# A change to a kernel

A Trainium2 kernel in raw Bass. Each change is traced through the code before it is run; then its result is given, and at the end why.

## The inputs

The reference program's inputs, by name, type and shape:

~~~text
L0_attn_hidden_states: float32 [2, 1024, 256]
L0_attn_Wq: float32 [2048, 256]
L0_attn_Wk: float32 [2048, 256]
L0_attn_Wv: float32 [2048, 256]
L0_attn_conv_q: float32 [2048, 4]
L0_attn_conv_k: float32 [2048, 4]
L0_attn_conv_v: float32 [2048, 4]
L0_attn_A_log: float32 [16]
L0_attn_dt_bias: float32 [2048]
L0_attn_Wsv: float32 [128, 128]
L0_attn_Wb1: float32 [32, 3]
L0_attn_bb1: float32 [32]
L0_attn_Wb2: float32 [1, 32]
L0_attn_bb2: float32 [1]
L0_attn_Wa1: float32 [32, 3]
L0_attn_ba1: float32 [32]
L0_attn_Wa2: float32 [1, 32]
L0_attn_ba2: float32 [1]
L0_attn_Wg1: float32 [128, 256]
L0_attn_Wg2: float32 [2048, 128]
L0_attn_bg2: float32 [2048]
L0_attn_norm_w: float32 [128]
L0_attn_Wo: float32 [256, 2048]
L0_ffn_w1: float32 [704, 256]
L0_ffn_w2: float32 [704, 256]
L0_ffn_w3: float32 [256, 704]
L1_attn_Wq: float32 [2048, 256]
L1_attn_Wk: float32 [512, 256]
L1_attn_Wv: float32 [512, 256]
L1_attn_Wo: float32 [256, 2048]
L1_attn_bo: float32 [256]
L1_ffn_w_gate_up: float32 [2048, 256]
L1_ffn_w_down: float32 [256, 1024]
L2_attn_wq: float32 [256, 256]
L2_attn_bq: float32 [256]
L2_attn_wk: float32 [256, 32]
L2_attn_bk: float32 [32]
L2_attn_wv: float32 [256, 32]
L2_attn_bv: float32 [32]
L2_attn_wo: float32 [256, 256]
L2_attn_bo: float32 [256]
L2_ffn_gate_weight: float32 [16, 256]
L2_ffn_fc_up_blocks_scale: float32 [16, 16, 128]
L2_ffn_fc_up_global_scale: float32 [1]
L2_ffn_fc_down_blocks_scale: float32 [16, 8, 256]
L2_ffn_fc_down_global_scale: float32 [1]
L2_ffn_fc_up_qweights: int32 [16, 256, 128]
L2_ffn_fc_down_qweights: int32 [16, 128, 256]
L3_attn_qkv_w: float32 [6144, 256]
L3_attn_out_w: float32 [256, 2048]
L3_attn_gate_w: float32 [2048, 256]
L3_attn_norm_w: float32 [2048]
L3_ffn_router_w: float32 [8, 256]
L3_ffn_w_gate: float32 [8, 256, 176]
L3_ffn_w_up: float32 [8, 256, 176]
L3_ffn_w_down: float32 [8, 176, 256]
L3_ffn_sw_gate: float32 [256, 704]
L3_ffn_sw_up: float32 [256, 704]
L3_ffn_sw_down: float32 [704, 256]
L3_ffn_shared_gate_w: float32 [256]
~~~

## The kernel

This version passes the check below. Parts that the changes do not touch are left out, as marked.

~~~python
from contextlib import ExitStack
import math
import numpy as np
import concourse.bass as bass
from concourse import mybir
ALU = mybir.AluOpType
ACT = mybir.ActivationFunctionType
F32 = mybir.dt.float32
I32 = mybir.dt.int32
AX = mybir.AxisListType.X
ds = bass.ds
P = 128
B, S, D = 2, 1024, 256
# ... lines 14 to 16 left out
NG = B * S // GRP
class Resident:
    pass
class Chain:
    def __init__(self, eng, sem, base):
        self.eng, self.sem, self.base, self.n, self.at = eng, sem, base, 0, {}
# ... lines 23 to 31 left out
    def link(self, instruction):
        self.need(self.did(instruction))
# ... lines 34 to 38 left out
def stage_semaphores(nc, c, prefix):
    held = []
    def sem(name):
        held.append(nc.alloc_semaphore(prefix + name))
        return held[-1]
# ... lines 44 to 48 left out
def store_output(nc, T, out):
    with nc.semaphore("stored") as stored, nc.Block() as block:
# ... lines 51 to 63 left out
TINY = 1e-10
W_Q, W_K, W_V, W_CONV, W_DT, W_A, W_BG = 0, 256, 512, 768, 780, 781, 782
W_O, W_G2, W_END = 783, 1039, 1167
def unit(t, off):
    return t - off if 0 <= t - off < NU0 else None
def delta_attention(nc, T, ins):
    with ExitStack() as c:
        sb = lambda n, s: c.enter_context(nc.sbuf_tensor("d_" + n, s, F32))
        sem = stage_semaphores(nc, c, "d_")
# ... lines 73 to 84 left out
        qkv = sb("qkv", [P, 3, 3, GRP])
# ... lines 86 to 100 left out
        TB, TT, Tm = sb("TB", [P, 2, P]), sb("TT", [P, 2, GRP]), sb("Tm", [P, GRP // 2])
        Xs = sb("Xs", [P, GRP // 2])
        khat, R, Dl = sb("khat", [P, GRP]), sb("R", [P, GRP]), sb("Dl", [P, GRP])
        St = sb("St", [P, 2, P])
        osq, og = sb("osq", [P, GRP]), sb("og", [P, 2, GRP])
        LAG = 4
        ms, rr = sb("ms", [P, NC]), sb("rr", [P, NC])
        psum = lambda n, s: c.enter_context(nc.psum_tensor("d_" + n, s, F32))
        fr = psum("fr", [P, 4, GRP])
        lpd, xy, ca, co = psum("lpd", [P, GRP]), psum("xy", [P, GRP]), psum("ca", [P, GRP]), psum("co", [P, GRP])
        tot_at = [2 * GRP - (2 * GRP >> lv) for lv in range(LV + 1)]
        xn, sq = T.f0w.rearrange("p a b -> p (a b)")[:, 0:NT * D].rearrange("p (t d) -> p t d", d=D), vtok[:].rearrange("p a (b d) -> p a b d", d=D)
        sq = sq.rearrange("p (g a) b d -> p g (a b) d", g=2)
        mean, var, rstd = sb("mean", [P, NG, NC]), sb("var", [P, NG, NC]), sb("rstd", [P, NG, NC])
        x_loaded = [sem(f"x_loaded{g}") for g in range(NG)]
        centred, squared, var_ready, rstd_ready = sem("centred"), sem("squared"), sem("var_ready"), sem("rstd_ready")
        xn_ready, turned, copied, filled = sem("xn_ready"), sem("turned"), sem("copied"), sem("filled")
        ORDER = [0, 2, 1, 3]
        turn_into = lambda i: ((lpd, xy), (ca, co))[i % 2]
        group = lambda t, g: t[:, g * NC:(g + 1) * NC]
        const_loaded, consts_set, tail_set = sem("const_loaded"), sem("consts_set"), sem("tail_set")
        loaded = [sem("loaded0"), sem("loaded1")]
# ... lines 123 to 129 stand in the diff
        beta_exp, rb_ready, al_mm, z_ready, rb_mm, mz_ready = sem("beta_exp"), sem("rb_ready"), sem("al_mm"), sem("z_ready"), sem("rb_mm"), sem("mz_ready")
        ez_ready, sp_ready, w_exp, w_ready, kq1_ready, dg_mm = sem("ez_ready"), sem("sp_ready"), sem("w_exp"), sem("w_ready"), sem("kq1_ready"), sem("dg_mm")
        diag_ready, out_spread, tt5_ready, tt6_ready, kh_mm, s0_ready = sem("diag_ready"), sem("out_spread"), sem("tt5_ready"), sem("tt6_ready"), sem("kh_mm"), sem("s0_ready")
        tg_mm, osq_ready, og_ready, ss_mm, ms_ready, ms_last = sem("tg_mm"), sem("osq_ready"), sem("og_ready"), sem("ss_mm"), sem("ms_ready"), sem("ms_last")
        rr_ready, yo_mm = sem("rr_ready"), sem("yo_mm")
        conv_k = {i: sem(f"conv_k_{i}") for i in (2,)}
        conv_q = {i: sem(f"conv_q_{i}") for i in (2,)}
        conv_v = {i: sem(f"conv_v_{i}") for i in (2,)}
        ezs_ready = {i: sem(f"ezs_ready_{i}") for i in (0, 2)}
        p_mm = {i: sem(f"p_mm_{i}") for i in (0, 1, 2, 3, 4, 5, 6)}
        masked = {i: sem(f"masked_{i}") for i in (0, 1, 2, 3, 4, 6)}
        scaled_kF = {i: sem(f"scaled_kF_{i}") for i in (0, 2, 4, 5, 6)}
        scaled_kq = {i: sem(f"scaled_kq_{i}") for i in (1, 3)}
        x_mm = {i: sem(f"x_mm_{i}") for i in (1, 2, 3, 4, 5, 6)}
        xs_ready = {i: sem(f"xs_ready_{i}") for i in (1, 2, 3, 4, 5, 6)}
        y_mm = {i: sem(f"y_mm_{i}") for i in (1, 2, 3, 4, 5)}
        tm_ready = {i: sem(f"tm_ready_{i}") for i in (2, 3, 4)}
        yt_mm = {i: sem(f"yt_mm_{i}") for i in (5, 6)}
        w_mm = {i: sem(f"w_mm_{i}") for i in (0, 1, 2, 3)}
        r_ready = {i: sem(f"r_ready_{i}") for i in (0, 1, 2, 3)}
        dl_mm = {i: sem(f"dl_mm_{i}") for i in (0, 1, 2, 3)}
# ... lines 151 to 172 left out
        TURNS = NU0 + 7
        with nc.Block() as block:
            @block.sync
            def _(sp):
# ... lines 177 to 193 left out
                for i in range(F0):
                    sp.dma_start(T.f0w[:, i], ins["f0w"][i]).then_inc(next_loaded, 16)
            @block.tensor
            def _(pe):
# ... lines 198 to 239 left out
                for t in range(TURNS):
# ... lines 241 to 347 left out
                    if (u := unit(t, 4)) is not None:
                        pe.wait_ge(kq1_ready, u + 1)
                        products(u, 0).then_inc(p_mm[0], 1)
                        for j in range(NC):
                            for r in range(NB):
                                last = nc.tensor.matmul(fr[band(r), 2, j * BW:(j + 1) * BW], kF[:, u % 2, blk(j, r)], qkv[:, u % 3, 0, blk(j, r)],
# ... lines 354 to 390 left out
                        pe.wait_ge(masked[1], u + 1)
                        in_blocks(0, low_b(1), Tb(1), range(NB), 0, 0).then_inc(x_mm[1], 1)
                    if (u := unit(t, 5)) is not None:
                        pe.wait_ge(r_ready[1], u + 1)
                        nc.tensor.matmul(ca[:, 0:P], TT[:, u % 2, ch_(1)], R[:, ch_(1)], start=True, stop=True).then_inc(dl_mm[1], 1)
                    if (u := unit(t, 4)) is not None:
                        pe.wait_ge(xs_ready[1], u + 1)
                        in_blocks(P, Xb, Tb(0), range(NB), 0, 0).then_inc(y_mm[1], 1)
                    if (u := unit(t, 2)) is not None:
                        if u == 0:
                            turn_group(2)
                            turn_group(3)
                            pe.wait_ge(const_loaded, 112)
                            pe.wait_ge(copied, KD * NG)
                            for i, bank in enumerate((lpd, xy, ca, co)):
                                for kd in range(KD):
                                    nc.tensor.matmul(bank[:], wg1[:, kd], T.xnT[:, kd, i * GRP:(i + 1) * GRP], start=(kd == 0), stop=(kd == KD - 1))
                    if (u := unit(t, 4)) is not None:
                        pe.wait_ge(scaled_kq[1], u + 1)
                        products(u, 2).then_inc(p_mm[2], 1)
                    if (u := unit(t, 5)) is not None:
# ... lines 412 to 425 stand in the diff
                    if (u := unit(t, 4)) is not None:
                        pe.wait_ge(masked[2], u + 1)
                        in_blocks(0, low_b(2), Tb(1), range(NB), 0, 0).then_inc(x_mm[2], 1)
                        pe.wait_ge(scaled_kF[2], u + 1)
                        products(u, 3).then_inc(p_mm[3], 1)
                    if (u := unit(t, 5)) is not None:
                        nc.tensor.matmul(co[:, ch_(1)], Dl[:, ch_(1)], MA[:, 2 + u % 2, ch_(1)], start=False, stop=True)
                        pe.wait_ge(r_ready[2], u + 1)
                        nc.tensor.matmul(ca[:, 0:P], TT[:, u % 2, ch_(2)], R[:, ch_(2)], start=True, stop=True).then_inc(dl_mm[2], 1)
                        nc.tensor.matmul(co[:, ch_(2)], St[:, u % 2], kq[:, u % 2, 1, ch_(2)], start=True, stop=False)
                    if (u := unit(t, 3)) is not None:
                        pe.wait_ge(a1_ready, u + 1)
                        for j in range(NC):
                            last = nc.tensor.transpose(fr[:, 1, ch_(j)], a1[:, j:j + 1].to_broadcast([P, P]), T.ident[:])
                        last.then_inc(al_mm, 1)
                    if (u := unit(t, 5)) is not None:
                        pe.wait_ge(dl_ready[2], u + 1)
                        nc.tensor.matmul(ca[:, 0:P], khat[:, ch_(2)], Dl[:, ch_(2)], start=True, stop=True).then_inc(s_mm[2], 1)
                    if t == TURNS - 2:
                        pe.wait_ge(next_summed, 1)
                        nc.tensor.matmul(fr[:, 0, 0:3], T.ones[:], T.f0sums[:, F0], start=True, stop=True).then_inc(next_mm, 1)
            @block.scalar
            def _(act):
# ... lines 449 to 458 left out
                square_group(1)
                spread_group(0)
                for t in range(TURNS):
                    if (u := unit(t, 4)) is not None:
                        if u >= 2:
                            act.wait_ge(og_ready, u - 1)
                        act.wait_ge(tg_mm, u + 1)
                        nc.scalar.activation(tg[:, u % 2], fr[:, 1, :], ACT.Tanh, bias=bgh[:, head(u) % 2], scale=0.5)
                    if (u := unit(t, 2)) is not None:
                        if u >= 2:
                            act.wait_ge(early_added, n_second(u))
                        if first(u):
                            act.wait_ge(conv_q[2], u + 1)
                        nc.scalar.activation(qkv[:, u % 3], qkv[:, u % 3], ACT.Silu).then_inc(silu, 1)
                    if (u := unit(t, 4)) is not None:
                        act.wait_ge(x_mm[1], u + 1)
                        nc.scalar.activation(Xs[:, 0:P], xy[:, 0:P], ACT.Copy).then_inc(xs_ready[1], 1)
                    if (u := unit(t, 5)) is not None:
                        act.wait_ge(dl_mm[1], u + 1)
                        nc.scalar.activation(Dl[:, ch_(1)], ca[:, 0:P], ACT.Copy).then_inc(dl_ready[1], 1)
                    if (u := unit(t, 3)) is not None:
# ... lines 480 to 492 stand in the diff
                        nc.scalar.activation(Xs[:, 0:P], xy[:, 0:P], ACT.Copy).then_inc(xs_ready[2], 1)
                    if (u := unit(t, 5)) is not None:
                        act.wait_ge(dl_mm[2], u + 1)
                        nc.scalar.activation(Dl[:, ch_(2)], ca[:, 0:P], ACT.Copy).then_inc(dl_ready[2], 1)
                    if (u := unit(t, 2)) is not None:
                        ch.after("err_sq", u)
                        nc.scalar.activation(sqs[:, 5], sqs[:, 5], ACT.Abs)
                        act.wait_ge(cross_ready, u + 1)
                        nc.scalar.activation(sqs[:, 2], fr[:, 3, :], ACT.Square).then_inc(vh_sq, 1)
                        if u < 2:
                            act.wait_ge(vt_mm, u + 1)
                        nc.scalar.activation(vtok[:, u % 4], fr[:, 0, :], ACT.Copy)
                    if (u := unit(t, 0)) is not None:
                        if u % 4 == 0:
                            act.wait_ge(*w_loaded(u))
                            nc.scalar.activation(negA[:, head(u) % 2], w_of(u)[:, W_A:W_A + 1], ACT.Exp)
                    if (u := unit(t, 3)) is not None:
                        act.wait_ge(z_ready, u + 1)
                        ch.did(nc.scalar.activation(ez[:], z[:], ACT.Abs, bias=w_of(u)[:, W_DT:W_DT + 1]), "ez_abs", u)
                    if (u := unit(t, 1)) is not None:
                        if u % 4 == 0:
# ... lines 514 to 547 left out
                    if (u := unit(t, 1)) is not None:
                        if u == 2:
                            act.wait_ge(proj_k, u + 1)
                        nc.scalar.activation(qkv[:, u % 3, 1], fr[:, 0, :], ACT.Copy, scale=tap(u, 1, 3)).then_inc(evac_k, 1)
# ... lines 552 to 573 left out
                    if (u := unit(t, 1)) is not None:
                        if u == 2:
                            act.wait_ge(proj_v, u + 1)
                        nc.scalar.activation(qkv[:, u % 3, 2], fr[:, 1, :], ACT.Copy, scale=tap(u, 2, 3)).then_inc(evac_v, 1)
# ... lines 578 to 598 left out
                    if (u := unit(t, 1)) is not None:
                        if u < 3:
                            act.wait_ge(proj_q, u + 1)
                        nc.scalar.activation(qkv[:, u % 3, 0], fr[:, 0, :], ACT.Copy, scale=tap(u, 0, 3)).then_inc(evac_q, 1)
# ... lines 603 to 619 left out
            def _(pool):
# ... lines 621 to 629 left out
                ch.link(nc.gpsimd.memset(pick[:], 0.0))
# ... lines 631 to 652 left out
                for t in range(TURNS):
# ... lines 654 to 683 left out
                    if (u := unit(t, 1)) is not None:
# ... lines 685 to 689 left out
                        pool.wait_ge(sums_ready, u + 1)
# ... lines 691 to 698 left out
                    if (u := unit(t, 2)) is not None:
                        pool.wait_ge(w_ready, u + 1)
                        nc.gpsimd.tensor_tensor(kq[:, u % 2, 0], qkv[:, u % 3, 1], tot[:, u % 2, 0:GRP], ALU.mult)
# ... lines 702 to 710 left out
                    if (u := unit(t, 5)) is not None:
# ... lines 712 to 716 left out
                        nc.gpsimd.tensor_tensor(rr[:], ms[:], T.mhalf[:, 0:1].to_broadcast([P, NC]), ALU.pow).then_inc(rr_ready, 1)
# ... lines 718 to 739 left out
            def _(dve):
# ... lines 741 to 743 left out
                def convolve(u, x, i):
                    into = qkv[:, u % 3, x, 3 - i:]
# ... lines 746 to 754 left out
                def centre_group(i):
                    g = ORDER[i]
                    dve.wait_ge(x_loaded[g], 16 if i else 32)
                    ch.link(nc.vector.tensor_reduce(mean[:, g], group(T.x, g), AX, ALU.add))
                    ch.link(nc.vector.tensor_scalar(mean[:, g], mean[:, g], 1.0 / D, None, ALU.mult))
# ... lines 760 to 770 left out
                for t in range(TURNS):
# ... lines 772 to 779 left out
                    if (u := unit(t, 3)) is not None:
# ... lines 781 to 783 left out
                        nc.vector.tensor_copy(sums[:, u % 3], sv[:, 0:3, :, 1]).then_inc(sums_ready, 1)
# ... lines 785 to 795 left out
                    if (u := unit(t, 4)) is not None:
                        dve.wait_ge(w_exp, u + 1)
                        nc.vector.tensor_scalar(tot[:, u % 2, 0:GRP], tot[:, u % 2, 0:GRP], TINY, -TINY, ALU.add, ALU.add).then_inc(w_ready, 1)
# ... lines 799 to 820 left out
                    if (u := unit(t, 2)) is not None:
# ... lines 822 to 826 left out
                        dve.wait_ge(evac_v, u + 1)
# ... lines 828 to 830 left out
                    if (u := unit(t, 3)) is not None:
                        dve.wait_ge(norms_ready, u + 1)
                        ch.did(nc.vector.reciprocal(iu[:, 0], iu[:, 0]), "norms_inv", u)
# ... lines 834 to 839 left out
                    if (u := unit(t, 4)) is not None:
                        dve.wait_ge(rb_mm, u + 1)
                        nc.vector.tensor_tensor(kF[:, u % 2], qkv[:, u % 3, 1], fr[:, 2, :], ALU.mult)
# ... lines 843 to 845 left out
                    if (u := unit(t, 4)) is not None:
                        if u >= NU0 - 1:
                            dve.wait_ge(w_ready, u + 1)
                        nc.vector.tensor_tensor(kq[:, u % 2, 1], qkv[:, u % 3, 0], tot[:, u % 2, 0:GRP], ALU.mult).then_inc(kq1_ready, 1)
# ... lines 850 to 891 left out
                            nc.vector.tensor_copy(St[:, u % 2], ca[:, 0:P]).then_inc(s0_ready, 1)
                        if not first(u):
                            dve.wait_ge(s_mm[0], u + 1)
                            nc.vector.scalar_tensor_tensor(St[:, u % 2], St[:, u % 2], tot[:, u % 2, tot_at[LV]:tot_at[LV] + 1], ca[:, 0:P], ALU.mult, ALU.add).then_inc(s_ready[0], 1)
                    if (u := unit(t, 2)) is not None:
                        if not first(u):
                            dve.wait_ge(conv_q[2], u + 1)
                            nc.vector.tensor_tensor(qkv[:, u % 3, :, 0:3], qkv[:, u % 3, :, 0:3], esum[:], ALU.add).then_inc(early_added, 1)
                    if (u := unit(t, 3)) is not None:
                        dve.wait_ge(hid_silu, u + 1)
                        ch.did(nc.vector.scalar_tensor_tensor(hid3[:], hid[:], 1.0, bc(mlp[:, 4], 1, NC), ALU.mult, ALU.mult), "hid_w", u)
                    if (u := unit(t, 4)) is not None:
                        ch.did(nc.vector.tensor_tensor(c3(TB[:, 0]), bc(eye[:], 1, NC), c3(MB[:, 0]), ALU.subtract), "tt0_ready", u)
                        ch.after("tt0_ready", u)
                        nc.vector.transpose(TB[:, 1], TB[:, 0])
                        dve.wait_ge(p_mm[1], u + 1)
                        mask(u, 1).then_inc(masked[1], 1)
                    if (u := unit(t, 3)) is not None:
                        nc.vector.reciprocal(ik[:], st[:, u % 2, 0])
                    if (u := unit(t, 5)) is not None:
                        dve.wait_ge(w_mm[1], u + 1)
# ... lines 913 to 918 stand in the diff
                        if u >= NU0 - 2:
                            dve.wait_ge(yo_mm, u + 1)
                        xt = T.x[:, tok(u) // P + 2, :]
                        nc.vector.scalar_tensor_tensor(xt, fr[:, 2 + 2 // 2, (2 % 2) * D:(2 % 2 + 1) * D], rr[:, 2:2 + 1], xt, ALU.mult, ALU.add)
                    if (u := unit(t, 3)) is not None:
                        if u == 0:
                            ch.after("hid_w", u)
# ... lines 926 to 939 stand in the diff
                    if (u := unit(t, 5)) is not None:
                        dve.wait_ge(s_mm[1], u + 1)
                        nc.vector.scalar_tensor_tensor(St[:, u % 2], St[:, u % 2], tot[:, u % 2, tot_at[LV] + 1:tot_at[LV] + 1 + 1], ca[:, 0:P], ALU.mult, ALU.add).then_inc(s_ready[1], 1)
                    if (u := unit(t, 4)) is not None:
                        ch.after("tb_ready[1]", u)
                        nc.vector.transpose(TB[:, 1], TB[:, 0])
                        if u == 0:
                            dve.wait_ge(p_mm[2], u + 1)
# ... lines 948 to 954 stand in the diff
                        dve.wait_ge(w_mm[2], u + 1)
# ... lines 956 to 963 stand in the diff
                    if (u := unit(t, 7)) is not None:
                        xt = T.x[:, tok(u) // P + 0, :]
                        nc.vector.scalar_tensor_tensor(xt, fr[:, 2 + 0 // 2, (0 % 2) * D:(0 % 2 + 1) * D], rr[:, 0:0 + 1], xt, ALU.mult, ALU.add)
                    if (u := unit(t, 3)) is not None:
                        ch.after("be_1", u)
                        nc.vector.reciprocal(be[:], be[:])
                    if (u := unit(t, 2)) is not None:
                        nc.vector.tensor_tensor(sqs[:, 6], fr[:, 3, :], qkv[:, u % 3, 2], ALU.mult).then_inc(cross_ready, 1)
                    if (u := unit(t, 4)) is not None:
                        dve.wait_ge(p_mm[3], u + 1)
                        mask(u, 3).then_inc(masked[3], 1)
                    if (u := unit(t, 3)) is not None:
                        dve.wait_ge(al_mm, u + 1)
                        nc.vector.tensor_tensor(z[:], qkv[:, u % 3, 1], fr[:, 1, :], ALU.mult).then_inc(z_ready, 1)
                    if (u := unit(t, 5)) is not None:
                        dve.wait_ge(s_mm[2], u + 1)
                        nc.vector.scalar_tensor_tensor(St[:, u % 2], St[:, u % 2], tot[:, u % 2, tot_at[LV] + 2:tot_at[LV] + 2 + 1], ca[:, 0:P], ALU.mult, ALU.add).then_inc(s_ready[2], 1)
                    if (u := unit(t, 4)) is not None:
                        dve.wait_ge(y_mm[2], u + 1)
                        ch.did(nc.vector.tensor_tensor(TB[:, 0], TB[:, 0], xy[:, P:2 * P], ALU.subtract), "tb_ready[2]", u)
                        ch.after("tb_ready[2]", u)
# ... lines 985 to 994 left out
                    if (u := unit(t, 7)) is not None:
                        xt = T.x[:, tok(u) // P + 1, :]
                        nc.vector.scalar_tensor_tensor(xt, fr[:, 2 + 1 // 2, (1 % 2) * D:(1 % 2 + 1) * D], rr[:, 1:1 + 1], xt, ALU.mult, ALU.add).then_inc(y_read[1], 1)
# ... lines 998 to 1009 left out
                    if (u := unit(t, 5)) is not None:
                        dve.wait_ge(w_mm[3], u + 1)
                        nc.vector.scalar_tensor_tensor(R[:, ch_(3)], vtok[:, u % 4, ch_(3)], pw[:, u % 3, 0, 3:3+1], ca[:, 0:P], ALU.mult, ALU.subtract).then_inc(r_ready[3], 1)
                    if (u := unit(t, 4)) is not None:
                        ch.after("tb_ready[3]", u)
                        nc.vector.transpose(TB[:, 1], TB[:, 0]).then_inc(tm_ready[3], 1)
                    if (u := unit(t, 3)) is not None:
                        if u == 0:
                            ch.after("poly", u)
                        dve.wait_ge(ezs_ready[0], u + 1)
                        ch.did(factor(0), "factor[0]", u)
                        ch.after("factor[0]", u)
                        ch.did(factor(1), "factor[1]", u)
                    if TURNS - 6 <= t < TURNS - 2:
                        dve.wait_ge(next_loaded, 16 * F0)
                        if t < TURNS - 3:
                            for i in range(2 * (t - TURNS + 6), 2 * (t - TURNS + 6) + 2):
                                if i == F0 - 1:
                                    ch.did(nc.vector.tensor_reduce(T.f0sums[:, i, 0:2], T.f0w[:, i, 0:D].rearrange("p (k h f) -> p h k f", k=KD, h=2), mybir.AxisListType.XY, ALU.add, apply_absolute_value=True))
                                    ch.did(nc.vector.tensor_reduce(T.f0sums[:, i, 2:3], T.f0w[:, i, D:2 * D], AX, ALU.add, apply_absolute_value=True))
                                    continue
                                ch.did(nc.vector.tensor_reduce(T.f0sums[:, i], T.f0w[:, i].rearrange("p (a f) -> p a f", a=3), AX, ALU.add, apply_absolute_value=True))
# ... lines 1032 to 1043 stand in the diff
    TOTAL = NG * NTL
    HALF = NTL - 1 if half else None
    up_of = lambda t: D if t == HALF else up_cols
    TURN = min(5, NTL - 1)
    with ExitStack() as c:
        sb = lambda n, s: c.enter_context(nc.sbuf_tensor(name + n, s, F32))
        psum = lambda n, s: c.enter_context(nc.psum_tensor(name + n, s, F32))
        sem = stage_semaphores(nc, c, name)
        EARLY = early.tiles if early is not None else 0
        later = sb("ws", [P, NTL - EARLY, up_cols + D]) if NTL > EARLY and not ternary else None
        ws_of = lambda t: T.f0w[:, t] if ternary else early.ws[:, t] if t < EARLY else later[:, t - EARLY]
        later_qs = c.enter_context(nc.sbuf_tensor(name + "qs", [P, NTL - EARLY, up_cols + D], I32)) if raw is not None else None
        qs_of = lambda t: None if raw is None else later_qs[:, t - EARLY]
        gs = early.gs if raw is not None else None
        act1, hid = sb("act1", [P, 2, GRP]), sb("hid", [P, 3, GRP])
        xn, sq = sb("xn", [P, NC, D]), sb("sq", [P, NC, D])
        mean, var, rstd = sb("mean", [P, NC]), sb("var", [P, NC]), sb("rstd", [P, NC])
        pg, py = psum("pg", [P, 2, parts, GRP]), psum("py", [P, 2, GRP])
        flip = psum("flip", [P, 2, GRP]) if out is None else None
        spread_rows, gates, gates_stored, shared_row = spread if spread is not None else (None,) * 4
        later_gates = sb("gate", [P, 4 - len(early.gates), GRP]) if spread is not None and len(early.gates) < 4 else None
        gate = early.gates + [later_gates[:, i] for i in range(4 - len(early.gates))] if spread is not None else None
        shared = sb("shared", [P, 2, GRP]) if shared_row is not None else None
        loaded = None if ternary else [early.loaded[t] if t < EARLY else sem(f"loaded{t}") for t in range(NTL)]
        prepared, expanded, stored, summed, sum_mm = (sem("prepared"), sem("expanded"), sem("stored"),
# ... lines 1069 to 1077 left out
        with nc.Block() as block:
            @block.sync
            def _(sp):
# ... lines 1081 to 1095 left out
                for t in range(0 if ternary else NTL):
# ... lines 1097 to 1113 left out
            def _(pe):
# ... lines 1115 to 1131 left out
                for n in range(TOTAL):
                    g, t = divmod(n, NTL)
                    if g == 0:
                        if prepare is not None and t < EARLY:
                            pe.wait_ge(early.prepared, t + 1)
                        elif prepare is not None:
                            pe.wait_ge(prepared, t + 1 - EARLY)
# ... lines 1139 to 1156 left out
            def _(act):
                func = {"sigmoid": ACT.Sigmoid, "silu": ACT.Silu, "relu2": ACT.Relu}[kind]
# ... lines 1159 to 1188 left out
            def _(dve):
                ch = Chain(dve, dve_steps, 0)
                def add(g):
                    dve.wait_ge(y_part, (g + 1) * NTL)
                    for h in range(2):
                        xt = T.x[:, g * NC + 2 * h:g * NC + 2 * h + 2, :]
                        last = nc.vector.tensor_tensor(xt, py[:, h].rearrange("p (j d) -> p j d", j=2), xt, ALU.add)
                    last.then_inc(added, 1)
                def centre(g):
                    xt = T.x[:, g * NC:(g + 1) * NC, :]
                    dve.wait_ge(added, g + 1)
                    ch.link(nc.vector.tensor_reduce(mean[:], xt, AX, ALU.add))
                    ch.link(nc.vector.tensor_scalar(mean[:], mean[:], 1.0 / D, None, ALU.mult))
                    if g:
                        dve.wait_ge(turned, KD * g)
                    nc.vector.tensor_tensor(xn[:], xt, bc(mean[:], 2, D), ALU.subtract).then_inc(centred, 1)
                def spread_of(g):
                    dve.wait_ge(squared, g + 1)
                    ch.link(nc.vector.tensor_reduce(var[:], sq[:], AX, ALU.add))
# ... lines 1208 to 1211 left out
                if prepare is not None:
                    for t in range(EARLY, 2):
                        if not ternary:
                            dve.wait_ge(loaded[t], 16 if raw is None else 32)
                        prepare(ch, t, ws_of(t), qs_of(t), gs).then_inc(prepared, 1)
                for n in range(TOTAL):
                    g, t = divmod(n, NTL)
                    if prepare is not None and g == 0 and t + 2 < NTL:
                        if not ternary:
                            dve.wait_ge(loaded[t + 2], 16 if raw is None else 32)
                        prepare(ch, t + 2, ws_of(t + 2), qs_of(t + 2), gs).then_inc(prepared, 1)
# ... lines 1223 to 1227 left out
                    if spread is not None:
# ... lines 1229 to 1235 left out
                        ch.link(nc.vector.tensor_tensor(h, a1, over[lo:], ALU.mult))
# ... lines 1237 to 1253 left out
QT = S // P
RISE = [7, 0, 6, 1, 5, 2, 4, 3]
def causal_attention(nc, T, ins):
    with ExitStack() as c:
        sb = lambda n, s: c.enter_context(nc.sbuf_tensor("c_" + n, s, F32))
        sem = stage_semaphores(nc, c, "c_")
# ... lines 1260 to 1271 left out
        sc, tp, po, py = psum("sc", [P, 2, 2, GRP]), psum("tp", [P, 2, GRP]), psum("po", [P, GRP]), psum("py", [P, GRP])
# ... lines 1273 to 1304 left out
        with nc.Block() as block:
            @block.sync
            def _(sp):
# ... lines 1308 to 1318 left out
                for t in range(T.f1.tiles):
# ... lines 1320 to 1474 left out
            def _(dve):
                ch = Chain(dve, dve_steps, 0)
                xt = T.x[:, (NG - 1) * NC:]
                ch.link(nc.vector.tensor_reduce(mean[:], xt, AX, ALU.add))
                ch.link(nc.vector.tensor_scalar(mean[:], mean[:], 1.0 / D, None, ALU.mult))
                nc.vector.tensor_tensor(xn[:], xt, bc(mean[:], 2, D), ALU.subtract).then_inc(centred, 1)
                dve.wait_ge(squared, 1)
                ch.link(nc.vector.tensor_reduce(var[:], sq[:], AX, ALU.add))
# ... lines 1483 to 1495 left out
                def add(n):
# ... lines 1497 to 1500 left out
                    xt = T.x[:, batch(n // QT) * QT + tile(n), :]
                    nc.vector.scalar_tensor_tensor(xt, py[:, 0:D], rinv[:, n % 4:n % 4 + 1], xt, ALU.mult, ALU.add).then_inc(added, 1)
# ... lines 1503 to 1505 left out
                for n in range(STEPS):
# ... lines 1507 to 1509 left out
                    nc.vector.reciprocal(rinv[:, n % 4:n % 4 + 1], rsum[:, n % 4:n % 4 + 1]).then_inc(rec, 1)
# ... lines 1511 to 1515 left out
def two_best(nc, ch, E, p, rest, key, sel, both, top, tot, order, weights, floor, parts=(0, 1, 2, 3)):
    TTS = lambda o, a, b, op: ch.link(nc.vector.tensor_tensor(o, a, b, op))
    def pick():
        ch.link(nc.vector.tensor_reduce(top[:], rest[:], AX, ALU.max))
        TTS(key[:], rest[:], bc(top[:], 2, E), ALU.is_equal)
        TTS(key[:], key[:], bc(order[:, 16 - E:16], 1, NT), ALU.mult)
        ch.link(nc.vector.tensor_reduce(top[:], key[:], AX, ALU.max))
        TTS(sel[:], key[:], bc(top[:], 2, E), ALU.is_equal)
    if 0 in parts:
        ch.link(nc.vector.tensor_reduce(tot[:], p[:], AX, ALU.add))
        ch.link(nc.vector.reciprocal(tot[:], tot[:]))
        TTS(p[:], p[:], bc(tot[:], 2, E), ALU.mult)
        ch.link(nc.vector.tensor_copy(rest[:], p[:]))
    if 1 in parts:
        pick()
        ch.link(nc.vector.tensor_copy(both[:], sel[:]))
        ch.link(nc.vector.tensor_scalar(sel[:], sel[:], 2.0, None, ALU.mult))
# ... lines 1533 to 1536 left out
    if 3 in parts:
        TTS(p[:], p[:], both[:], ALU.mult)
        ch.link(nc.vector.tensor_reduce(tot[:], p[:], AX, ALU.add))
        if floor:
            ch.link(nc.vector.tensor_scalar(tot[:], tot[:], floor, None, ALU.add))
        ch.link(nc.vector.reciprocal(tot[:], tot[:]))
# ... lines 1543 to 1546 left out
def rotary_attention(nc, T, ins):
    with ExitStack() as c:
        sb = lambda n, s: c.enter_context(nc.sbuf_tensor("r_" + n, s, F32))
        sem = stage_semaphores(nc, c, "r_")
# ... lines 1551 to 1565 left out
        lg, e1, p, key, sel, both = [sb(n, [P, NT, E2]) for n in ("lg", "e1", "p", "key", "sel", "both")]
# ... lines 1567 to 1609 left out
        for use in range(2 * NT):
# ... lines 1611 to 1632 left out
        with nc.Block() as block:
            @block.sync
            def _(sp):
                sp.dma_start(bo[:], ins["b2o"]).then_inc(late_loaded, 16)
                sp.dma_start(T.f2.gs[:], ins["gs"]).then_inc(T.f2.gs_loaded, 16)
                for t in range(T.f2.tiles):
# ... lines 1639 to 1820 left out
            def _(act):
# ... lines 1822 to 1876 left out
                ch.link(nc.scalar.activation(e1[:], lg[:], ACT.Abs))
                ch.link(nc.scalar.activation(e1[:], e1[:], ACT.Exp, scale=-1.0))
# ... lines 1879 to 1909 left out
            def _(dve):
# ... lines 1911 to 1925 left out
                def late_centre():
                    xt = T.x[:, (NG - 1) * NC:]
                    ch.link(nc.vector.tensor_reduce(mean[:], xt, AX, ALU.add))
                    ch.link(nc.vector.tensor_scalar(mean[:], mean[:], 1.0 / D, None, ALU.mult))
                    nc.vector.tensor_tensor(xn[:], xt, bc(mean[:], 2, D), ALU.subtract).then_inc(late_centred, 1)
                def late_variance():
                    dve.wait_ge(late_squared, 1)
                    ch.link(nc.vector.tensor_reduce(var[:], sq[:], AX, ALU.add))
# ... lines 1934 to 1959 left out
                def normalise(t):
# ... lines 1961 to 1963 left out
                    nc.vector.reciprocal(rinv[:, t % 2], otok[:, t % 2, :, D2]).then_inc(inverted, 1)
# ... lines 1965 to 1968 left out
                for s in range(ALL):
# ... lines 1970 to 1984 left out
                    if s == 8:
                        dve.wait_ge(softplus_ready, 1)
                        ch.link(nc.vector.tensor_scalar(lg[:], lg[:], 0.0, None, ALU.min))
                        ch.link(nc.vector.tensor_tensor(lg[:], lg[:], e1[:], ALU.subtract))
                        ch.link(nc.vector.tensor_reduce(top[:], lg[:], AX, ALU.max))
# ... lines 1990 to 1999 left out
                for t in range(T.f2.tiles):
                    dve.wait_ge(T.f2.loaded[t], 32)
                    dequantise(nc, ch, T.f2.ws[:, t], T.f2.qs[:, t], T.f2.gs).then_inc(T.f2.prepared, 1)
# ... lines 2003 to 2007 left out
def decay_attention(nc, T, ins):
    with ExitStack() as c:
        sb = lambda n, s: c.enter_context(nc.sbuf_tensor("e_" + n, s, F32))
        sem = stage_semaphores(nc, c, "e_")
# ... lines 2012 to 2027 left out
        lg, e1, p, key, sel, both = [sb(n, [P, NT, E3]) for n in ("lg", "e1", "p", "key", "sel", "both")]
# ... lines 2029 to 2034 left out
        py = c.enter_context(nc.psum_tensor("e_py", [P, 2, GRP], F32))
# ... lines 2036 to 2053 left out
        with nc.Block() as block:
# ... lines 2055 to 2246 left out
            def _(dve):
                ch = Chain(dve, dve_steps, 0)
                def late_centre():
                    xt = T.x[:, (NG - 1) * NC:]
                    ch.link(nc.vector.tensor_reduce(mean[:], xt, AX, ALU.add))
                    ch.link(nc.vector.tensor_scalar(mean[:], mean[:], 1.0 / D, None, ALU.mult))
                    nc.vector.tensor_tensor(xn[:], xt, bc(mean[:], 2, D), ALU.subtract).then_inc(late_centred, 1)
                def late_variance():
                    dve.wait_ge(late_squared, 1)
                    ch.link(nc.vector.tensor_reduce(var[:], sq[:], AX, ALU.add))
# ... lines 2257 to 2260 left out
                for n in range(N + 2):
# ... lines 2262 to 2277 left out
                    if n < N:
                        dve.wait_ge(loaded[n % 3], 16 * (n // 3) + 16)
                        dve.wait_ge(pj_read, 4 * n + 2)
                        nc.vector.tensor_scalar(qkT[:, n % 2], qkT[:, n % 2], TINY, -TINY, ALU.add, ALU.add).then_inc(rounded, 1)
# ... lines 2282 to 2284 left out
                        nc.vector.tensor_scalar(v[:, n % 2], v[:, n % 2], TINY, -TINY, ALU.add, ALU.add).then_inc(v_ready, 1)
# ... lines 2286 to 2299 left out
                        nc.vector.tensor_scalar(kvd[:, n % 2], kvd[:, n % 2], TINY, -TINY, ALU.add, ALU.add).then_inc(kvd_ready, 1)
# ... lines 2301 to 2324 left out
                    if u >= 0 and u % NU3 == NU3 - 1:
# ... lines 2326 to 2328 left out
                        for k in range(4):
                            xt = T.x[:, gu * 4 + k, :]
                            last = nc.vector.scalar_tensor_tensor(xt, py[:, k // 2, (k % 2) * D:(k % 2 + 1) * D], rms[:, k:k + 1], xt, ALU.mult, ALU.add)
# ... lines 2332 to 2338 left out
                    if n == ROUTE + 1:
                        ch.need(ch.n)
                        ch.link(nc.vector.tensor_reduce(top[:], lg[:], AX, ALU.max))
# ... lines 2342 to 2346 left out
                    if n == ROUTE + 7:
                        dve.wait_ge(shared_ready, 1)
                        ch.link(nc.vector.tensor_scalar(T.g3[:, E3], zs[:], 0.5, 0.5, ALU.mult, ALU.add))
                        dve.sem_inc(gates_ready, 1)
def build_program(nc, ins, out, stages):
    with ExitStack() as c:
        sb = lambda n, s: c.enter_context(nc.sbuf_tensor(n, s, F32))
        T = Resident()
        T.x, T.xnT = sb("x_res", [P, NT, D]), sb("xnT", [P, KD, B * S])
        T.ident, T.ones, T.mhalf = sb("ident", [P, P]), sb("ones", [P, P]), sb("mhalf", [P, 1])
        T.ins = ins
        T.ternary = sb("ternary", [P, 3])
        T.g2, T.g3 = sb("g2", [P, E2, NT]), sb("g3", [P, E3 + 1, NT])
        T.w2 = T.g2[:].rearrange("p e t -> p t e")
        T.w3 = T.g3[:, 0:E3].rearrange("p e t -> p t e")
        T.out = out
        T.gates3 = nc.dram_tensor("gates3", (E3 + 1, B * S), F32).ap()
        T.gates_stored = nc.alloc_semaphore("gates_stored")
        T.gates2 = nc.dram_tensor("gates2", (E2, B * S), F32).ap()
        T.gates2_stored = nc.alloc_semaphore("gates2_stored")
        hand = sb("hand", [P, HAND])
        def part(at, *dims):
            flat = hand[:, at:at + math.prod(dims)]
# ... lines 2370 to 2376 stand in the diff
        T.r_consts = []
        for dims in ((KD, W2), (W2,), (QT, D2), (QT, D2), (KD, E2), (E2,)):
            T.r_consts.append(part(at, *dims))
            at += math.prod(dims)
        T.r_consts.append(part(11 * D, KD, D))
        T.f2.tiles = 1
        T.f2.ws, T.f2.qs = part(at, 1, 2 * D), part(at + 2 * D, 1, 2 * D).bitcast(I32)
        T.f2.gates, T.f2.gs = [part(at + 4 * D, GRP)], part(at + 6 * D, 2)
        early = c.enter_context(ExitStack())
        T.f0w, T.f0sums = [early.enter_context(nc.sbuf_tensor(n, s, F32)) for n, s in (("f0w", [P, F0, 3 * D]), ("f0sums", [P, F0 + 1, 3]))]
        for name, stage in STAGES:
            if name == "l0f":
                T.c_consts = nc.alloc_semaphore("c_consts")
                T.c_head_loaded = [nc.alloc_semaphore(f"c_head_loaded{i}") for i in range(3)]
                T.c_group_loaded = [nc.alloc_semaphore(f"c_group_loaded{i}") for i in range(2)]
            if name == "l1a":
                T.f1.loaded = [nc.alloc_semaphore(f"f1_loaded{t}") for t in range(2)]
            if name == "l1f":
                T.r_loaded, T.r_late_loaded = nc.alloc_semaphore("r_loaded"), nc.alloc_semaphore("r_late_loaded")
            if name == "l2a":
                T.f2.loaded = [nc.alloc_semaphore(f"f2_loaded{t}") for t in range(1)]
                T.f2.gate_loaded = [nc.alloc_semaphore("f2_gate_loaded0")]
                T.f2.prepared, T.f2.gs_loaded = nc.alloc_semaphore("f2_early_prepared"), nc.alloc_semaphore("f2_gs_loaded")
            if name == "l2f":
                T.e_wts = sb("e_wts", [P, 3, E_END])
                T.e_loaded = [nc.alloc_semaphore(f"e_loaded{i}") for i in range(3)]
            if name == "l3a":
                T.f3.tiles = 17
                T.f3.ws, gate = sb("f3ws", [P, 17, 3 * D]), sb("f3gate", [P, 4, GRP])
                T.f3.gates = [gate[:, i] for i in range(4)]
                T.f3.loaded = [nc.alloc_semaphore(f"f3_loaded{t}") for t in range(17)]
                T.f3.gate_loaded = [nc.alloc_semaphore(f"f3_gate_loaded{i}") for i in range(4)]
# ... lines 2409 to 2418 left out
def quantise(nc, T, ch, t, w):
    if t == F0 - 1:
        w = w[:, 0:2 * D]
        both = w[:, 0:D].rearrange("p (k h f) -> p h k f", k=KD, h=2)
        pieces = [both[:, 0], both[:, 1], w[:, D:2 * D]]
    else:
        pieces = [w[:, a * D:(a + 1) * D] for a in range(3)]
    for a, piece in enumerate(pieces):
        ch.did(nc.vector.tensor_scalar(piece, piece, T.ternary[:, a:a + 1], MAGIC, ALU.mult, ALU.add))
    ch.need(ch.n)
    ch.link(nc.vector.tensor_scalar(w, w, -MAGIC, 1.0, ALU.add, ALU.min))
    return nc.vector.tensor_scalar(w, w, -1.0, None, ALU.max)
def ffn0(nc, T, ins):
    feed_forward(nc, T, "f0", F0, "sigmoid", None, prepare=lambda ch, t, w, q, gs: quantise(nc, T, ch, t, w), ternary=True, norms=NG - 1, half=True, early=T.f0,
                 ahead=[(T.c_wkv0, ins["wkv1"][0], T.c_group_loaded[0]), (T.c_wqo0, ins["wqo1"][0], T.c_head_loaded[0]),
                        (T.c_bias, ins["bo1"], T.c_consts)])
def ffn1(nc, T, ins):
    feed_forward(nc, T, "f1", 8, "silu", ins["f1w"], norms=NG - 1, early=T.f1,
                 ahead=[(dst, ins[name], arrived) for dst, name, arrived in zip(
                     T.r_consts, ("w2qkv", "b2qkv", "sin", "cos", "gate2", "order", "w2o"), [T.r_loaded] * 4 + [T.r_late_loaded] * 3)])
def dequantise(nc, ch, w, q, gs):
    ch.link(nc.vector.scalar_tensor_tensor(w, q, -8.0, w, ALU.add, ALU.mult))
# ... lines 2441 to 2452 left out
def ffn3(nc, T, ins):
    feed_forward(nc, T, "f3", 17, "silu", ins["f3w"], spread=(experts_of, T.gates3, T.gates_stored, E3), out=T.out, half=True, early=T.f3)
# ... lines 2455 to 2467 left out
def layout(v):
# ... lines 2469 to 2493 left out
    def by_tile_of(up, down):
# ... lines 2495 to 2499 left out
        tiles = np.concatenate(turned + [fill(down).reshape(n, P, D)], 2)
        if F % P == P // 2:
            both = np.concatenate([m[-1, 0:P // 2] for m in rows])
            tiles[-1] = 0.0
            tiles[-1, :, 0:D] = both.transpose(2, 1, 0).reshape(P, D)
            tiles[-1, P // 2:, D:2 * D] = down[-(P // 2):]
        return tiles
    on_all = lambda r: np.broadcast_to(r, (P,) + r.shape)
    f["f0w"] = by_tile_of([l0("w1"), l0("w2")], l0("w3").T)
# ... lines 2509 to 2545 left out
    both = lambda experts, shared: np.concatenate([l3f(experts).transpose(0, 2, 1).reshape(-1, D), l3f(shared).T])
# ... lines 2547 to 2560 left out
~~~

## The check

Each version is built for the chip and then run in the instruction-level simulator with its race detector on. The run must end, and the outputs must be finite and agree with the reference within bounds. A version can fail by a data race, a semaphore race, a deadlock, NaN or inf, wrong values, a read of memory that it has not written, or a refusal by the build. The simulator fills memory that was never written with NaN and refuses most reads of bytes that still belong to an earlier tile.

## Change 1, to the kernel above

~~~diff
--- before.py
+++ after.py
@@ -123,7 +123,7 @@
         next_loaded, next_summed, next_mm = sem("next_loaded"), sem("next_summed"), sem("next_mm")
         act_steps, pool_steps, dve_steps = sem("act_steps"), sem("pool_steps"), sem("dve_steps")
         proj_k, evac_k, proj_q, tail_q, evac_q, proj_v = sem("proj_k"), sem("evac_k"), sem("proj_q"), sem("tail_q"), sem("evac_q"), sem("proj_v")
-        evac_v, early_added, silu, round_k, round_v, round_q = sem("evac_v"), sem("early_added"), sem("silu"), sem("round_k"), sem("round_v"), sem("round_q")
+        evac_v, early_added, silu, added_upper = sem("evac_v"), sem("early_added"), sem("silu"), sem("added_upper")
         vt_mm, vh_mm, err_ready, cross_ready, vh_sq, stat_mm = sem("vt_mm"), sem("vh_mm"), sem("err_ready"), sem("cross_ready"), sem("vh_sq"), sem("stat_mm")
         stat_read, sT_mm, st_sums, sums_ready, norms_ready, s3_ready = sem("stat_read"), sem("sT_mm"), sem("st_sums"), sem("sums_ready"), sem("norms_ready"), sem("s3_ready")
         wo_ready, eq_ready, hid_ready, hid_silu, beta_in, a1_ready = sem("wo_ready"), sem("eq_ready"), sem("hid_ready"), sem("hid_silu"), sem("beta_in"), sem("a1_ready")
@@ -412,14 +412,16 @@
                         pe.wait_ge(dl_ready[1], u + 1)
                         nc.tensor.matmul(ca[:, 0:P], khat[:, ch_(1)], Dl[:, ch_(1)], start=True, stop=True).then_inc(s_mm[1], 1)
                     if (u := unit(t, 2)) is not None:
-                        pe.wait_ge(round_k, u + 1)
+                        pe.wait_ge(silu, u + 1)
+                        if u >= 5:
+                            pe.wait_ge(added_upper, u - 4)
                         nc.tensor.matmul(fr[:, 3, :], wsv[:], qkv[:, u % 3, 1], start=True, stop=True).then_inc(vh_mm, 1)
                     if (u := unit(t, 5)) is not None:
                         pe.wait_ge(s_ready[1], u + 1)
                         nc.tensor.matmul(ca[:, 0:P], kq[:, u % 2, 0, ch_(2)], St[:, u % 2], start=True, stop=True).then_inc(w_mm[2], 1)
                     if (u := unit(t, 2)) is not None:
                         if u < 3:
-                            pe.wait_ge(round_v, u + 1)
+                            pe.wait_ge(silu, u + 1)
                         for j in range(NC):
                             last = nc.tensor.transpose(fr[:, 0, ch_(j)], qkv[:, u % 3, 2, ch_(j)], T.ident[:])
                         last.then_inc(vt_mm, 1)
@@ -480,13 +482,13 @@
                         act.wait_ge(beta_in, u + 1)
                         nc.scalar.activation(be[:], bx[:], ACT.Exp, scale=-1.0).then_inc(beta_exp, 1)
                     if (u := unit(t, 2)) is not None:
-                        act.wait_ge(round_k, u + 1)
+                        act.wait_ge(silu, u + 1)
                         nc.scalar.activation(sqs[:, 0], qkv[:, u % 3, 1], ACT.Square)
-                        act.wait_ge(round_v, u + 1)
+                        act.wait_ge(silu, u + 1)
                         nc.scalar.activation(sqs[:, 1], qkv[:, u % 3, 2], ACT.Square)
                         act.wait_ge(err_ready, u + 1)
                         ch.did(nc.scalar.activation(sqs[:, 3], sqs[:, 5], ACT.Square), "err_sq", u)
-                        act.wait_ge(round_q, u + 1)
+                        act.wait_ge(silu, u + 1)
                         nc.scalar.activation(sqs[:, 4], qkv[:, u % 3, 0], ACT.Square)
                     if (u := unit(t, 4)) is not None:
                         act.wait_ge(x_mm[2], u + 1)
@@ -913,6 +915,12 @@
                         nc.vector.scalar_tensor_tensor(R[:, ch_(1)], vtok[:, u % 4, ch_(1)], pw[:, u % 3, 0, 1:1+1], ca[:, 0:P], ALU.mult, ALU.subtract).then_inc(r_ready[1], 1)
                     if (u := unit(t, 3)) is not None:
                         nc.vector.reciprocal(iu[:, 1], pw[:, u % 3, 4])
+                    if t == TURNS - 1:
+                        dve.wait_ge(next_mm, 1)
+                        ch.link(nc.vector.tensor_scalar(T.ternary[:], fr[:, 0, 0:3], 1.0 / (704 * D), 1e-8, ALU.mult, ALU.add))
+                        ch.link(nc.vector.reciprocal(T.ternary[:], T.ternary[:]))
+                        for i in range(T.f0.tiles):
+                            quantise(nc, T, ch, i, T.f0w[:, i]).then_inc(T.f0.prepared, 1)
                     if (u := unit(t, 7)) is not None:
                         if u >= NU0 - 3:
                             dve.wait_ge(rr_ready, u + 1)
@@ -926,14 +934,10 @@
                         ch.did(nc.vector.tensor_reduce(ba[:], hid3[:].rearrange("p c (m j) -> p c m j", m=2), AX, ALU.add), "ba_ready", u)
                     if (u := unit(t, 7)) is not None:
                         xt = T.x[:, tok(u) // P + 3, :]
-                        nc.vector.scalar_tensor_tensor(xt, fr[:, 2 + 3 // 2, (3 % 2) * D:(3 % 2 + 1) * D], rr[:, 3:3 + 1], xt, ALU.mult, ALU.add)
+                        nc.vector.scalar_tensor_tensor(xt, fr[:, 2 + 3 // 2, (3 % 2) * D:(3 % 2 + 1) * D], rr[:, 3:3 + 1], xt, ALU.mult, ALU.add).then_inc(added_upper, 1)
                     if (u := unit(t, 3)) is not None:
                         ch.after("ba_ready", u)
                         nc.vector.tensor_scalar(bx[:], ba[:, :, 0], mb2[:, 0:1], -87.0, ALU.add, ALU.max).then_inc(beta_in, 1)
-                    if (u := unit(t, 2)) is not None:
-                        dve.wait_ge(silu, u + 1)
-                        nc.vector.tensor_scalar(qkv[:, u % 3, 1], qkv[:, u % 3, 1], TINY, -TINY, ALU.add, ALU.add).then_inc(round_k, 1)
-                        nc.vector.tensor_scalar(qkv[:, u % 3, 2], qkv[:, u % 3, 2], TINY, -TINY, ALU.add, ALU.add).then_inc(round_v, 1)
                     if (u := unit(t, 4)) is not None:
                         dve.wait_ge(y_mm[1], u + 1)
                         ch.did(nc.vector.tensor_tensor(TB[:, 0], TB[:, 0], xy[:, P:2 * P], ALU.subtract), "tb_ready[1]", u)
@@ -948,7 +952,7 @@
                         mask(u, 2).then_inc(masked[2], 1)
                     if (u := unit(t, 2)) is not None:
                         if u < 2:
-                            dve.wait_ge(round_v, u + 1)
+                            dve.wait_ge(silu, u + 1)
                         dve.wait_ge(vh_mm, u + 1)
                         nc.vector.tensor_tensor(sqs[:, 5], fr[:, 3, :], qkv[:, u % 3, 2], ALU.subtract).then_inc(err_ready, 1)
                     if (u := unit(t, 5)) is not None:
@@ -956,8 +960,6 @@
                         nc.vector.scalar_tensor_tensor(R[:, ch_(2)], vtok[:, u % 4, ch_(2)], pw[:, u % 3, 0, 2:2+1], ca[:, 0:P], ALU.mult, ALU.subtract).then_inc(r_ready[2], 1)
                     if (u := unit(t, 3)) is not None:
                         nc.vector.scalar_tensor_tensor(a1[:], ba[:, :, 1], mb2[:, 1:2], iu[:, 1], ALU.add, ALU.mult).then_inc(a1_ready, 1)
-                    if (u := unit(t, 2)) is not None:
-                        nc.vector.tensor_scalar(qkv[:, u % 3, 0], qkv[:, u % 3, 0], TINY, -TINY, ALU.add, ALU.add).then_inc(round_q, 1)
                     if (u := unit(t, 3)) is not None:
                         dve.wait_ge(beta_exp, u + 1)
                         ch.did(nc.vector.tensor_scalar(be[:], be[:], 1.0, None, ALU.add), "be_1", u)
@@ -1032,12 +1034,6 @@
                         else:
                             ch.need(ch.n)
                             nc.vector.tensor_reduce(T.f0sums[:, F0], T.f0sums[:, 0:F0].rearrange("p t a -> p a t"), AX, ALU.add).then_inc(next_summed, 1)
-                    if t == TURNS - 1:
-                        dve.wait_ge(next_mm, 1)
-                        ch.link(nc.vector.tensor_scalar(T.ternary[:], fr[:, 0, 0:3], 1.0 / (704 * D), 1e-8, ALU.mult, ALU.add))
-                        ch.link(nc.vector.reciprocal(T.ternary[:], T.ternary[:]))
-                        for i in range(T.f0.tiles):
-                            quantise(nc, T, ch, i, T.f0w[:, i]).then_inc(T.f0.prepared, 1)
 def feed_forward(nc, T, name, NTL, kind, w, half=False, spread=None, prepare=None, raw=None, ternary=False, out=None, norms=NG, ahead=(), early=None):
     parts = 1 if kind == "relu2" else 2
     up_cols = parts * D
@@ -2370,7 +2366,7 @@
             return flat if len(dims) == 1 else flat.rearrange("p (a b) -> p a b", a=dims[0])
         T.c_wkv0, T.c_wqo0, T.c_bias = part(0, 2 * D), part(2 * D, 2 * D), part(4 * D, D)
         T.f0, T.f1, T.f2, T.f3 = Resident(), Resident(), Resident(), Resident()
-        T.f0.tiles, T.f0.prepared = 2, nc.alloc_semaphore("f0_early_prepared")
+        T.f0.tiles, T.f0.prepared = 1, nc.alloc_semaphore("f0_early_prepared")
         T.f1.tiles = 2
         T.f1.ws = part(5 * D, 2, 3 * D)
         W2, at = D + 2 * G2 * D2, 0
~~~

### Trace

1. Hunks in order.
   - Semaphores `round_k/v/q` go and `added_upper` arrives.
   - PE waits on `silu`, plus `added_upper >= u - 4` for u >= 5, before the `vh_mm` matmul into `fr[:, 3]`. The transposes into `fr[:, 0]` wait on `silu`.
   - ACT squares into `sqs` 0, 1 and 4 wait on `silu`.
   - The `TURNS - 1` block (reads `fr[:, 0, 0:3]`, writes `T.ternary` and `f0w`) moves up before the unit-7 adds.
   - The k=3 add increments `added_upper`.
   - The DVE in-place TINY operations on `qkv` parts 1, 2 and 0 are removed, with the `silu` wait.
   - The `err_ready` subtraction waits on `silu` for u < 2.
   - `T.f0.tiles` goes from 2 to 1.

2. Values. `ALU.add` of TINY then -TINY moves an element by about 1e-10 at most, and only when it is small. Do later readers need that? The readers are squares, matmuls, products, a subtraction and a transpose, all on the same F32 bytes that `Silu` wrote. No dtype changes. No printed line turns a shift of 1e-10 in q, k or v into a visible one.

3. Producer of `qkv`. ACT writes all three parts and increments `silu` once per unit. At t=2, u=0, PE waits for 1; at t=3, for 2; in the last such turn, for NU0. ACT waits for its own `silu` before squaring, so that read-after-write has a completion wait. The DVE subtraction waits for `vh_mm >= u + 1`, whose matmul waited for `silu >= u + 1`, so u >= 2 is ordered as well.

4. Bank `fr[:, 3]`, first hazard: does the new matmul overwrite unit u-1's values while they are read? Their readers are DVE `sqs[:, 5]`, DVE `sqs[:, 6]` (`cross_ready`) and ACT `Square(fr[:, 3, :])`. The ACT square waits for `cross_ready` and precedes the next `Silu` on the same strict-FIFO queue. So `silu >= u + 1` puts all three behind the matmul.

5. Second hazard on that bank: the output rows. At turn t, DVE adds unit t-7 with k=2 from `fr[:, 3, 0:256]`, then k=3 from `fr[:, 3, 256:512]`, and the latter increments `added_upper`. The matmul at that turn has u = t-2, so unit t-7 is u-5 and its increment makes the count u-4. At t=7, u=5, the wait is for 1, from unit 0; at t=8 it is for 2. For u < 5 there is no unit-7 read. The k=2 add is earlier in DVE order. The k=0 and k=1 adds read bank 2, not bank 3. The count fits.

6. Can `added_upper` deadlock? The k=3 add of turn t stands before any DVE wait for this turn's `vh_mm`. Earlier in the turn DVE waits for `p_mm[1]` and `w_mm[1]`; `ba_ready` is its own step. Products 0, `x_mm[1]` and unit 5's second-chunk work stand before vh in PE order. The output rows that the adds read are written before vh in PE order. Nothing printed waits on the new matmul.

7. What else did `round_k` order? It implied all DVE work up to the `beta_in` operation. For PE at t >= 4, `masked[1]` is waited before vh, and DVE increments it partway through its unit-4 work. Between that and the old place only the unit-7 adds read `fr` bank 3. At t=2 and 3 the cover is `silu`, which for first units waits `conv_q[2]`; other users of bank 3 in those two turns sit in left-out lines, and no printed line shows an open one.

8. ACT's lost waits: could `sqs[:, 0]` be rewritten while the PE statistics of u-1 still read it? For t >= 3, ACT waits for `beta_in` of unit t-3 right before the square, and DVE increments it directly before the old `round_k` operation. The implied DVE history is the same. For `sqs[:, 4]` the remaining wait is `err_ready`; what lies between it and the old `round_q` is `R[:, ch_(2)]` and `a1`, neither touching `sqs`. This closes.

9. Refilling `qkv[:, u % 3]`: `evac_k` at turn t writes unit t-1's slot, last used by t-4. DVE `kF` and `kq` reads of t-4 precede `masked[1]` and `beta_in`, and ACT waits for `beta_in` before its evacuations. The removed waits carried no more for this slot.

10. Transposes into `fr[:, 0]`: the earlier contents are unit u's q projection and the convolution inputs. ACT evacuates before `Silu(u)`, which waits for `conv_q[2]` or `early_added`. The new wait therefore covers the old data. The second `silu` wait repeats one PE has already passed.

11. Conditional waits next to the removal. `mask(u, 2)` waits for `p_mm[2]` only at u=0; later, `s_mm[1]` of unit t-5 stands after products 2 in PE order, and DVE waits for it just before. `vtok` waits for `vt_mm` only at u < 2; from t=4, ACT's `x_mm[2]` wait stands after the transposes in PE order. `a1` reads `iu[:, 1]` behind `ch.after("ba_ready", u)`, a later DVE step. None leaned on the rounds.

12. Moved block. DVE gives `next_summed` at TURNS-3; PE consumes it at the end of TURNS-2 and gives `next_mm`. At TURNS-1 DVE waits for 1 before the adds, so the producer needs only completed DVE turns. The printed PE units that write `fr[:, 0]` are over by then. `f0w` is not reduced after TURNS-4, and those reductions are on DVE, waited for by `ch.need(ch.n)`. `ch` numbering follows code order, so no later count is pinned to a number. The unit-7 waits for `rr_ready` and `yo_mm` are unchanged.

13. One early tile. `T.f0.prepared` reaches 1. In `ffn0`, EARLY is 1: PE waits `early.prepared >= 1` for t=0, then `prepared >= t + 1 - 1`, which is 1 for t=1. DVE prepares `range(1, 2)`, which is tile 1, then t+2 = 2 onwards. Each tile is quantised once, under a matching count. `ws_of` is `T.f0w[:, t]` for every t, and `T.ternary` was written in the previous block. There is no gap or double quantisation.

14. Forecast: a pass. The riskiest new access is the `vh_mm` write into `fr[:, 3]` beside the k=2 and k=3 output reads, closed by `pe.wait_ge(added_upper, u - 4)`. The residual doubt is left-out readers of `fr` at turns 2 and 3.

Verdict before the run: it passes the check (chance of passing: 85 in 100).

### Result

The version passed the check. It also gave the right result on a Trainium2 chip.

## Why change 1 passed

A near version failed with a data race:

~~~text
PsumBankConflict: PSUM bank conflict (core 0): PE WRITE(d_fr) and the earlier DVE READ(d_fr) both use PSUM bank 3, partitions 0-31, and nothing orders them: the earlier instruction is DVE instruction #286 and engine PE is only synchronized with DVE instructions through #282.
[cut]
~~~

From that version to this one:

~~~diff
--- before.py
+++ after.py
@@ -124,5 +124,5 @@
         act_steps, pool_steps, dve_steps = sem("act_steps"), sem("pool_steps"), sem("dve_steps")
         proj_k, evac_k, proj_q, tail_q, evac_q, proj_v = sem("proj_k"), sem("evac_k"), sem("proj_q"), sem("tail_q"), sem("evac_q"), sem("proj_v")
-        evac_v, early_added, silu = sem("evac_v"), sem("early_added"), sem("silu")
+        evac_v, early_added, silu, added_upper = sem("evac_v"), sem("early_added"), sem("silu"), sem("added_upper")
         vt_mm, vh_mm, err_ready, cross_ready, vh_sq, stat_mm = sem("vt_mm"), sem("vh_mm"), sem("err_ready"), sem("cross_ready"), sem("vh_sq"), sem("stat_mm")
         stat_read, sT_mm, st_sums, sums_ready, norms_ready, s3_ready = sem("stat_read"), sem("sT_mm"), sem("st_sums"), sem("sums_ready"), sem("norms_ready"), sem("s3_ready")
@@ -414,6 +414,6 @@
                     if (u := unit(t, 2)) is not None:
                         pe.wait_ge(silu, u + 1)
-                        if u:
-                            pe.wait_ge(sums_ready, u)
+                        if u >= 5:
+                            pe.wait_ge(added_upper, u - 4)
                         nc.tensor.matmul(fr[:, 3, :], wsv[:], qkv[:, u % 3, 1], start=True, stop=True).then_inc(vh_mm, 1)
                     if (u := unit(t, 5)) is not None:
@@ -935,5 +935,5 @@
                     if (u := unit(t, 7)) is not None:
                         xt = T.x[:, tok(u) // P + 3, :]
-                        nc.vector.scalar_tensor_tensor(xt, fr[:, 2 + 3 // 2, (3 % 2) * D:(3 % 2 + 1) * D], rr[:, 3:3 + 1], xt, ALU.mult, ALU.add)
+                        nc.vector.scalar_tensor_tensor(xt, fr[:, 2 + 3 // 2, (3 % 2) * D:(3 % 2 + 1) * D], rr[:, 3:3 + 1], xt, ALU.mult, ALU.add).then_inc(added_upper, 1)
                     if (u := unit(t, 3)) is not None:
                         ch.after("ba_ready", u)
~~~

The weakest place is the `vh_mm` matmul. It overwrites all of `fr[:, 3, :]`, while DVE's unit-7 adds with k=2 and k=3 still take their operands from `fr[:, 3, 0:256]` and `fr[:, 3, 256:512]`. Before the change `pe.wait_ge(round_k, u + 1)` covered them, because that DVE operation followed both adds.

Now the k=3 add increments `added_upper`. The matmul at turn t has u = t-2 and waits for u-4 once u >= 5. The adds of that turn belong to unit u-5, whose increment brings the count to u-4. The k=2 add is earlier in DVE's FIFO, and below u = 5 there is no unit-7 read.

The near version had `pe.wait_ge(sums_ready, u)` instead. `sums_ready` is raised by an early copy in the DVE turn, ahead of the adds. Its message names a PE write and an earlier DVE read of `d_fr` in bank 3, with PE synchronized only through #282 while the read is #286. The message does not name the lines, but the gap of four fits the k=3 add. The printed PE wait before the matmul that reaches furthest in DVE order is `r_ready[1]`, and after that operation DVE issues the `iu[:, 1]` reciprocal, the k=2 add, the `ba` reduction and the k=3 add. The k=2 add, two operations after `r_ready[1]`, is left open by the same wait.

The PSUM page gives the deciding rule: engines sharing a bank and quadrant must be ordered by semaphore.

The trace in hindsight. The forecast was right. Step 5 decided it: the count u-4 is the increment of unit t-7, and it covers both reads of bank 3. Step 4 ends with the order reversed: `silu >= u + 1` puts the matmul behind the three reads, not the reads behind the matmul; its argument is otherwise sound. Step 6 has a false sentence, "Nothing printed waits on the new matmul": DVE has `dve.wait_ge(vh_mm, u + 1)`, as step 3 itself says. The absence of a deadlock holds because that wait stands after the k=3 add in DVE order. Steps 7, 10 and 12 leaned partly on left-out lines, for other users of `fr` and for how `Chain` counts. The pass settles for the checker the doubt about `fr` readers at turns 2 and 3, and the removed rounding did not push the outputs out of bounds.

To carry over. When a removed operation also carried a cross-engine wait, list every earlier access on its engine that the wait covered, and check that the replacement semaphore is raised at or after the last one touching the same PSUM bank.
